# Feed-forward with expert routing, causal linear attention, then the feed-forward again

A Trainium2 kernel in raw Bass, and a series of changes to it. Each change is traced through the code, then its result is given.

The kernel keeps `X` in SBUF as 32 tiles of 128 rows and passes over it three times: `ffn(0)`, `attention()` and `ffn(1)`. Each pass runs eight blocks of four tiles, with even and odd blocks taken from the two batch entries, and the attention step `t` prepares block `n + 1` while it finishes the chunks of block `n`. In attention PE forms products of fp16 high and low parts, ACT makes the high parts, DVE masks the scores and updates `X`, and Pool makes further low parts, adds the bias and keeps the running state `zst`. Block preparation shares PSUM banks 6 and 7, the scores use banks 0 to 3, and the outputs, state and projection use banks 4 and 5. Each engine has its own instruction stream, and only counting semaphores order one stream against another.

## The inputs

The reference program's inputs, by name, type and shape:

~~~text
L0_attn_x: float32 [2, 2048, 256]
L0_attn_Wq: float32 [256, 256]
L0_attn_bq: float32 [256]
L0_attn_Wk: float32 [256, 256]
L0_attn_bk: float32 [256]
L0_attn_Wv: float32 [256, 256]
L0_attn_bv: float32 [256]
L0_attn_Wo: float32 [256, 256]
L0_attn_bo: float32 [256]
L0_ffn_router_w: float32 [4, 256]
L0_ffn_rn_g: float32 [256]
L0_ffn_rn_b: float32 [256]
L0_ffn_w1: float32 [4, 256, 512]
L0_ffn_ln_g: float32 [4, 512]
L0_ffn_ln_b: float32 [4, 512]
L0_ffn_w2: float32 [4, 512, 256]
L0_ffn_on_g: float32 [256]
L0_ffn_on_b: float32 [256]
~~~

## The kernel

This version passes the check below. Parts that the changes do not touch are left out, as marked.

~~~python
from contextlib import ExitStack
import concourse.bass as bass
from concourse import mybir
ALU = mybir.AluOpType
ACT = mybir.ActivationFunctionType
AX = mybir.AxisListType
F32 = mybir.dt.float32
F16 = mybir.dt.float16
U32 = mybir.dt.uint32
RMAX = bass.bass_isa.ReduceOp.max
P = 128
EPS = 1e-5
EPS_GATE = 1e-8
EXPONENT = 0x7F800000
TINY = 2.0 ** -40
TINY_ATT = 2.0 ** -16
S_SHIFT = 2.0 ** -19
STD_SHIFT = 64.0
def macaron_kernel(nc, x, Wq, bq, Wk, bk, Wv, bv, Wo, bo, router_w, rn_g, rn_b, w1, ln_g, ln_b, w2, on_g, on_b, out):
    NB, T, D = x.shape
    E, _, H = w1.shape
    NT = NB * T // P
    KC = D // P
    HC = H // P
    TB = 4
    BT = TB * P
    NBLK = NT // TB
    NSTD = 3 * E
    NU = TB * E // 2
    NA = E * HC
    NO = E * TB
    HD = 16
    HPC = P // HD
    NG = D // HD // 4
    NX = 16 * HPC
    x_t = x.rearrange("b (n p) d -> p (b n) d", p=P)
    out_t = out.rearrange("b (n p) d -> p (b n) d", p=P)
    with ExitStack() as ctx:
        def sb(name, shape, dt=F32):
            return ctx.enter_context(nc.sbuf_tensor(name, shape, dt))
        def sem(name):
            return ctx.enter_context(nc.semaphore(name))
        bank = [ctx.enter_context(nc.psum_tensor(f"bank{i}", [P, 512], F32)) for i in range(8)]
        X = sb("X", [P, NT, D])
# ... lines 45 to 119 left out
        NMX = 7
# ... lines 121 to 197 left out
        (a_zero, a_mask, a_w, a_wh, a_wl, a_qk, a_qf, a_qh, a_kh, a_qp, a_kl, a_kt, a_kth, a_ktl, a_v, a_vf,
         a_vh, a_vl, a_xb, a_s, a_sm, a_sh, a_sl, a_y, a_ysb, a_yt, a_ytc, a_wo, a_x, a_dz, a_dzm, a_z) = (
            sem("a_" + n) for n in (
            "queries_cleared", "masks", "weights_T_psum", "weights_high", "weights_low", "qk_psum", "qk_copied",
            "q_high", "k_high", "q_parts", "k_parts", "ktok_psum", "ktok_high", "ktok_low", "v_psum",
            "v_copied", "v_high", "v_low", "bias_added", "scores_psum", "scores_masked", "scores_high", "scores_low",
            "y_psum", "y_copied", "yT_psum", "yT_copied", "proj_psum", "x_updated", "kv_psum", "kv_masked",
# ... lines 205 to 209 left out
        def wait(eng, s, value):
            if isinstance(value, int) and value <= 0:
                return
            eng.wait_ge(s, value)
        def tile0(n, n0, par):
            return (n - par - n0) * (TB // 2) + par * (NT // 2)
        class Steps:
            def __init__(self, eng, s, at=0):
                self.eng, self.s, self.at = eng, s, at
            def __call__(self, ins):
                ins.then_inc(self.s, 1)
                self.at = self.at + 1
                self.eng.wait_ge(self.s, self.at)
        def blocks(eng, n0, body):
            body(n0, 0, False)
            body(n0 + 1, 1, False)
            with eng.Fori(n0 // 2 + 1, (n0 + NBLK) // 2 - 1, 1) as pair:
                body(2 * pair, 0, False)
                body(2 * pair + 1, 1, False)
            body(n0 + NBLK - 2, 0, False)
            return body(n0 + NBLK - 1, 1, True)
        @block.sync
        def _(sp):
# ... lines 233 to 242 left out
            def expand(n):
                wait(sp, a_qp, n + 1)
                for half in range(2):
                    cols = slice(half * BT // 2, (half + 1) * BT // 2)
                    wait(sp, a_s, NG * TB * (n - 1) + NG * 2 * (half + 1))
                    for j in range(HPC):
                        rows = slice(j * HD, (j + 1) * HD)
# ... lines 250 to 254 left out
            def store(n):
                for par in range(2):
                    sp.wait_ge(s_x, TB * (n + par + 1))
                    t0 = tile0(n + par, NBLK, par)
                    sp.dma_start(out_t[:, bass.ds(t0, TB), :], X[:, bass.ds(t0, TB), :]).then_inc(s_out, 16)
# ... lines 260 to 263 left out
        def _(pool):
# ... lines 265 to 293 left out
            def bc(a):
                return a.unsqueeze(2).to_broadcast([P, TB, E])
            def norm_factors(stats, f, at, done):
                me, qe, mo, qo = (stats[:, :, k] for k in (1, 2, 4, 5))
                pool.tensor_tensor(f[:, 0], me, mo, ALU.add)
                pool.tensor_tensor(f[:, 1], me, mo, ALU.subtract)
                at(pool.tensor_tensor(f[:, 2], qe, qo, ALU.add))
                pool.tensor_tensor(f[:, 3], f[:, 0], half_, ALU.mult)
# ... lines 302 to 309 left out
            def rs(g, at, router):
                wait(pool, s_mv, g + 1)
                wait(pool, s_h, g)
                norm_factors(xst, xf, at, s_rs)
                if not router:
                    return
                at(pool.tensor_tensor(r2a[:, :], xf[:, 8], xrs, ALU.mult))
                at(pool.tensor_tensor(r2b[:, :], r2a[:, :], xrs, ALU.mult))
                at(pool.tensor_tensor(r2c[:, :], r2b[:, :], eps_, ALU.add))
                at(pool.tensor_tensor(r2d[:, :], r2c[:, :], nhalf[:, :, 0], ALU.pow))
                at(pool.tensor_tensor(r2[:, :], r2d[:, :], qri.to_broadcast([P, TB]), ALU.mult))
            def logits(n, at):
                wait(pool, s_lg, n + 1)
                at(pool.tensor_tensor(lga[:, :, :], lsb[:, :, 0:E], lsb[:, :, E:2 * E], ALU.add))
                at(pool.tensor_tensor(lgb[:, :, :], lga[:, :, :], bc(r2[:, :]), ALU.mult))
                pool.tensor_tensor(lgc[:, :, :], lgb[:, :, :], routc[:, :].unsqueeze(1).to_broadcast([P, TB, E]),
                                   ALU.add).then_inc(s_lgl, 1)
            def less_max(n, at):
                wait(pool, s_lmax, n + 1)
                pool.tensor_tensor(lgd[:, :, :], lgc[:, :, :], bc(lmax[:, :]), ALU.subtract).then_inc(s_lgm, 1)
            def std(n, at):
                wait(pool, s_vare, n + 1)
                wait(pool, s_s12, n)
                wait(pool, s_coef, n)
                at(pool.tensor_tensor(sd[:, :, :], vare[:, :, :], phalf[:, :, :], ALU.pow))
                pool.tensor_tensor(sds[:, :, :], sd[:, :, :], inv_std[:, :, :], ALU.mult).then_inc(s_sd, 1)
                pool.tensor_tensor(rsd[:, :, :], vare[:, :, :], nhalf[:, :, :], ALU.pow).then_inc(s_rsd, 1)
            def post_stats(n, at):
                wait(pool, s_amv, n + 1)
                wait(pool, s_z, TB * n)
                norm_factors(ast, af, at, s_ars)
            def post(n, par, f, at):
                for t in range(TB):
                    xt = X[:, tile0(n, f * NBLK, par) + t, :]
                    wait(pool, s_z, TB * n + (t + 1))
                    at(pool.tensor_tensor(z[:, t, :], z[:, t, :], ong[:, :], ALU.mult))
                    at(pool.tensor_tensor(z[:, t, :], z[:, t, :], onb[:, :], ALU.add))
                    pool.tensor_tensor(xt, xt, z[:, t, :], ALU.add).then_inc(s_x, 1)
            def ffn(f):
# ... lines 349 to 359 left out
                def body(n, par, last):
                    first = isinstance(n, int) and n == n0
                    at = Steps(pool, pool_done, start if first else (n - n0) * per + (start - n_post))
                    if not first:
# ... lines 364 to 368 left out
                    if not last:
                        logits(n + 1, at)
                        less_max(n + 1, at)
                        std(n + 1, at)
                    if f == 0 and first:
                        pool.wait_ge(p_gl, E + 1)
                        pool.wait_ge(p_g, E)
                        pool.memset(qx.rearrange("p a b c d -> p (a b c d)").bitcast(F32), 0.0).then_inc(a_zero, 1)
                    return at
                at = blocks(pool, n0, body)
                post_stats(n0 + NBLK - 1, at)
                post(n0 + NBLK - 1, 1, f, at)
                step.at = at.at
            def attention():
                pool.wait_ge(s_x, TB * NBLK)
                pool.memset(zst, 0.0).then_inc(a_mask, 1)
                pool.wait_ge(a_mask, 1)
                def add_bias(n, par):
                    t0 = tile0(n, 0, par)
                    wait(pool, s_h, n + (NBLK + 1))
                    xt = X[:, bass.ds(t0, TB), :]
                    pool.tensor_tensor(xt, xt, boB[:, :].unsqueeze(1).to_broadcast([P, TB, D]),
                                       ALU.add).then_inc(a_xb, 1)
                def value_low(n, par):
                    wait(pool, a_vh, n + 1)
                    pool.tensor_tensor(vtok[:, par, 1], vf, vtok[:, par, 0], ALU.subtract).then_inc(a_vl, 1)
                def score_low(c, cp, g):
                    wait(pool, a_sh, NG * c + (g + 1))
                    wait(pool, a_y, c - 1)
                    pool.tensor_tensor(shl[:, cp, 1, g], sm[:, g], shl[:, cp, 0, g], ALU.subtract).then_inc(a_sl, 1)
                def add_state(c, par):
                    wait(pool, a_dzm, c + 1)
                    wait(pool, a_y, c + 1)
                    pool.tensor_tensor(zst[:, par], zst[:, par], dz, ALU.add).then_inc(a_z, 1)
                at = Steps(pool, pool_done, step.at)
                rs(NBLK, at, False)
                add_bias(0, 0)
                value_low(0, 0)
                for g in range(NG):
                    score_low(0, 0, g)
                start = at.at
                per = 7
                def body(n, par, last):
                    at = Steps(pool, pool_done, n * per + start)
                    for t in range(TB):
                        c = n * TB + t
                        if t == 0 and not last:
                            rs(n + (NBLK + 1), at, False)
                        if not (last and t == TB - 1):
                            for g in range(NG):
                                score_low(c + 1, (t + 1) % 2, g)
                        add_state(c, par)
                        if t == 1 and not last:
                            add_bias(n + 1, 1 - par)
                        if t == 2 and not last:
                            value_low(n + 1, 1 - par)
                    return at
                at = blocks(pool, 0, body)
                step.at = at.at
            ffn(0)
            attention()
            pool.wait_ge(a_x, TB * NBLK)
            ffn(1)
        @block.vector
        def _(dve):
            step = Steps(dve, dve_done)
            dve.wait_ge(l_w1, 16 * E)
            w1v = w1r[:, :, :, :].rearrange("p e c n -> p (e c) n")
            step(dve.tensor_reduce(rsum[:, :], w1v, AX.X, ALU.add))
            step(dve.tensor_scalar(rmean[:, :], rsum[:, :], 1.0 / H, None, ALU.mult))
            for k in range(E * KC):
                last = dve.tensor_scalar(w1v[:, k, :], w1v[:, k, :], rmean[:, k:k + 1], None, ALU.subtract)
            last.then_inc(p_c, 1)
            dve.wait_ge(p_c, 1)
# ... lines 443 to 494 left out
            step(dve.scalar_tensor_tensor(out=routw[:, :, E:2 * E], in0=rwg[:, :, :], scalar=qr,
                                          in1=routw[:, :, 0:E], op0=ALU.mult, op1=ALU.subtract))
            step(dve.tensor_scalar(beth[:, :], betr[:, :], bscale[0:NSTD], None, ALU.mult))
            step(dve.scalar_tensor_tensor(out=betl[:, :], in0=betr[:, :], scalar=bscale[0:NSTD], in1=beth[:, :],
                                          op0=ALU.mult, op1=ALU.subtract))
            step(dve.tensor_tensor(pick[:, 0:E], identf[0:NSTD, 0:E], identf[0:NSTD, E:2 * E], ALU.add))
            step(dve.tensor_reduce(pick[:, E:E + 1], pick[:, 0:E], AX.X, ALU.add))
# ... lines 502 to 513 left out
            for e in range(E):
                dve.wait_ge(p_hi, e + 1)
                dve.scalar_tensor_tensor(out=w1l[:, e].rearrange("p c n -> p (c n)"),
                                         in0=w1g[:, e].rearrange("p c n -> p (c n)"), scalar=q1,
                                         in1=w1h[:, e].rearrange("p c n -> p (c n)"),
                                         op0=ALU.mult, op1=ALU.subtract)
                dve.wait_ge(p_gh, e + 1)
                dve.scalar_tensor_tensor(out=graml[:, :, e, :],
                                         in0=bank[4 + e % 2][:, :].rearrange("p (c n) -> p c n", c=KC),
                                         scalar=1.0 / H, in1=gramh[:, :, e, :],
                                         op0=ALU.mult, op1=ALU.subtract).then_inc(p_gl, 1)
            for e in range(E):
                dve.wait_ge(p_hi, E + e + 1)
                last = dve.scalar_tensor_tensor(out=w2l[:, e].rearrange("p c n -> p (c n)"),
                                                in0=w2r[:, e].rearrange("p c n -> p (c n)"), scalar=q2,
                                                in1=w2h[:, e].rearrange("p c n -> p (c n)"),
                                                op0=ALU.mult, op1=ALU.subtract)
            last.then_inc(p_gl, 1)
            for k in range(3):
                dve.wait_ge(a_wh, k + 1)
                dve.scalar_tensor_tensor(out=wTl[:, k].rearrange("p c n -> p (c n)"), in0=bank[k][:, :], scalar=qa,
                                         in1=wTh[:, k].rearrange("p c n -> p (c n)"),
                                         op0=ALU.mult, op1=ALU.subtract).then_inc(a_wl, 1)
            dve.wait_ge(l_x, 16 * NBLK)
            def x_stats(g, t0):
                wait(dve, s_rs, g)
                for t in range(TB):
                    last = dve.bn_stats(xst[:, t, :], X[:, t0 + t, :])
                last.then_inc(s_mv, 1)
            def hT_low(g, par):
                for c in range(KC):
                    wait(dve, s_hTh, KC * g + (c + 1))
                    dve.tensor_tensor(hTl[:, par, c, :], bank[6 + c][:, :], hTh[:, par, c, :],
                                      ALU.subtract).then_inc(s_hTl, 1)
            def h_twice(n):
                wait(dve, s_hr, n + 1)
                wait(dve, s_var, NU * n)
                dve.scalar_tensor_tensor(out=h2.rearrange("p t d -> p (t d)"),
                                         in0=h[:, :, :].rearrange("p t d -> p (t d)"), scalar=2.0,
                                         in1=hr.rearrange("p t d -> p (t d)"),
                                         op0=ALU.mult, op1=ALU.subtract).then_inc(s_h2, 1)
            def logits_copy(n):
                wait(dve, s_L, n + 1)
                wait(dve, s_lgl, n)
                dve.tensor_copy(lsb[:, :, :].rearrange("p t e -> p (t e)"),
                                bank[6][:, 0:TB * 2 * E]).then_inc(s_lg, 1)
            def logits_max(n):
                wait(dve, s_lgl, n + 1)
                wait(dve, s_lgm, n)
                dve.tensor_reduce(lmax[:, :], lgc[:, :, :], AX.X, ALU.max).then_inc(s_lmax, 1)
# ... lines 564 to 575 left out
            def std_parts(n, at):
                wait(dve, s_sd, n + 1)
                wait(dve, s_ST, n)
                at(dve.tensor_copy(s12[:, :, 0:E], sds[:, :, :]))
                dve.tensor_tensor(s12[:, :, E:2 * E], sds[:, :, :], s12[:, :, 0:E], ALU.subtract)
                dve.tensor_copy(s12[:, :, 2 * E:3 * E], s12[:, :, 0:E]).then_inc(s_s12, 1)
            def relu_low(n, e, m):
# ... lines 583 to 586 left out
                dve.scalar_tensor_tensor(out=Rl[:, e % 2, m, :], in0=bank[m][:, :], scalar=0.0,
                                         in1=Rh[:, e % 2, m, :], op0=ALU.max, op1=ALU.subtract).then_inc(s_Rl, 1)
            def accumulate(n, par, e, t):
                o = e * TB + t
# ... lines 591 to 602 left out
            def acc_stats(n):
                wait(dve, s_acc, NO * (n + 1))
                wait(dve, s_ars, n)
                for t in range(TB):
                    last = dve.bn_stats(ast[:, t, :], acc[:, t, :])
                last.then_inc(s_amv, 1)
            def guard(n):
                wait(dve, s_var, NU * n + NU)
                wait(dve, s_rsd, n)
                dve.tensor_scalar(vare[:, :, :], var[:, :, :], 0.0, epsq, ALU.max, ALU.add).then_inc(s_vare, 1)
# ... lines 613 to 638 left out
            def ffn(f):
# ... lines 640 to 642 left out
                x_stats(g0, 0)
                hT_low(g0, 0)
                h_twice(n0)
                logits_copy(n0)
# ... lines 647 to 657 left out
                def body(n, par, last):
                    first = isinstance(n, int) and n == n0
                    at = Steps(dve, dve_done, start if first else (n - n0) * per + start)
                    if not first:
# ... lines 662 to 668 left out
                    if not last:
                        hT_low(n + (1 + g0 - n0), 1 - par)
                        h_twice(n + 1)
                    for t in range(TB):
# ... lines 673 to 689 left out
                    for t in range(TB):
                        accumulate(n, par, 2, t)
                        if t == 1 and not last:
                            std_parts(n + 1, at)
                    for t in range(TB):
                        accumulate(n, par, 3, t)
                        if t == 0 and not last:
                            choose(n + 1, at)
                        if t == 1 and not last:
                            weigh(n + 1, 1 - par, at)
                    return at
                at = blocks(dve, n0, body)
                acc_stats(n0 + NBLK - 1)
                step.at = at.at
            def attention():
                dve.wait_ge(s_x, TB * NBLK)
                def qk_low(n, par):
                    wait(dve, a_qh, n + 1)
                    for half in range(2):
                        wait(dve, a_qx[half], NX * n)
                    dve.tensor_tensor(qp[:, :, 1], qf[:, par], qp[:, :, 0], ALU.subtract).then_inc(a_qp, 1)
                    wait(dve, a_kh, n + 1)
                    dve.tensor_tensor(kp[:, par, :, 1], kf, kp[:, par, :, 0], ALU.subtract).then_inc(a_kl, 1)
                def ktok_low(n, par):
                    for j in range(2):
                        wait(dve, a_kth, 2 * n + (j + 1))
                        rows = slice(2 * j, 2 * j + 2)
                        dve.tensor_tensor(ktok[:, par, 1, rows].rearrange("p t d -> p (t d)"), bank[6 + j][:, :],
                                          ktok[:, par, 0, rows].rearrange("p t d -> p (t d)"),
                                          ALU.subtract).then_inc(a_ktl, 1)
                def values(n):
                    wait(dve, a_kt, 2 * n + 2)
                    wait(dve, a_kl, n + 1)
                    for j in range(2):
                        wait(dve, a_v, 2 * n + (j + 1))
                        dve.scalar_tensor_tensor(out=vf[:, 2 * j:2 * j + 2],
                                                 in0=bank[6 + j][:, :].rearrange("p (t d) -> p t d", t=2), scalar=aev,
                                                 in1=bvB[:, :].unsqueeze(1).to_broadcast([P, 2, D]),
                                                 op0=ALU.mult, op1=ALU.add).then_inc(a_vf, 1)
                def mask_scores(c, g):
                    wait(dve, a_s, NG * c + (g + 1))
                    wait(dve, a_sl, NG * (c - 1) + (g + 1))
                    dve.scalar_tensor_tensor(out=sm[:, g], in0=bank[g][:, :].rearrange("p (j t) -> p j t", j=4),
                                             scalar=S_SHIFT, in1=causal[:, :].unsqueeze(1).to_broadcast([P, 4, P]),
                                             op0=ALU.mult, op1=ALU.mult).then_inc(a_sm, 1)
                def update_x(c, tile):
                    wait(dve, a_wo, c + 1)
                    dve.tensor_tensor(X[:, tile, :], bank[5][:, 0:D], X[:, tile, :], ALU.add).then_inc(a_x, 1)
                def mask_kv(c):
                    wait(dve, a_dz, c + 1)
                    wait(dve, a_z, c)
                    dve.scalar_tensor_tensor(out=dz, in0=bank[5][:, 0:D].rearrange("p (c v) -> p c v", c=KC),
                                             scalar=S_SHIFT, in1=sameh[:, :].unsqueeze(1).to_broadcast([P, KC, P]),
                                             op0=ALU.mult, op1=ALU.mult).then_inc(a_dzm, 1)
                x_stats(NBLK, 0)
                hT_low(NBLK, 0)
                qk_low(0, 0)
                ktok_low(0, 0)
                values(0)
                for g in range(NG):
                    mask_scores(0, g)
                def body(n, par, last):
                    for t in range(TB):
                        c = n * TB + t
                        if t == 0 and not last:
                            x_stats(n + (NBLK + 1), tile0(n + 1, 0, 1 - par))
                        if not (last and t == TB - 1):
                            mask_scores(c + 1, 0)
                            mask_scores(c + 1, 1)
                        if t > 0:
                            if t == 1:
                                wait(dve, a_xb, n + 1)
                            update_x(c - 1, tile0(n, 0, par) + (t - 1))
                        elif not (isinstance(n, int) and n == 0):
                            update_x(c - 1, tile0(n - 1, 0, 1 - par) + (TB - 1))
                        if not (last and t == TB - 1):
                            mask_scores(c + 1, 2)
                            mask_scores(c + 1, 3)
                        if not last:
                            if t == 0:
                                hT_low(n + (NBLK + 1), 1 - par)
                            if t == 1:
                                qk_low(n + 1, 1 - par)
                            if t == 2:
                                ktok_low(n + 1, 1 - par)
                                values(n + 1)
                        mask_kv(c)
                blocks(dve, 0, body)
                update_x(TB * NBLK - 1, NT - 1)
            ffn(0)
            attention()
            dve.wait_ge(a_x, TB * NBLK)
            ffn(1)
        @block.scalar
        def _(act):
            act.dma_start(gamB[:, :, :].rearrange("p e n -> p (e n)"),
                          ln_g.rearrange("(a e) n -> a (e n)", a=1).to_broadcast([P, E * H])).then_inc(l_gam, 16)
            act.dma_start(rw[:, :], router_w).then_inc(l_rw, 16)
# ... lines 788 to 797 left out
            for e in range(E):
                for b in range(2):
                    act.wait_ge(p_wt, 2 * e + b + 1)
                    if e >= 2 and b == 0:
                        act.wait_ge(p_g, e - 1)
                    act.activation(w1T[:, e % 2, 2 * b:2 * b + 2, :].rearrange("p c n -> p (c n)"),
# ... lines 804 to 818 left out
            def h_rows(g, t0, used):
                wait(act, s_rs, g + 1)
                wait(act, s_T, KC * g)
                wait(act, s_h2, used)
                for t in range(TB):
                    last = act.activation(h[:, t, :], X[:, t0 + t, :], ACT.Identity,
                                          bias=xnr[:, t:t + 1], scale=xrs[:, t:t + 1])
                last.then_inc(s_h, 1)
            def h_round(g):
                act.wait_ge(s_h, g + 1)
                act.activation(hr.rearrange("p t d -> p (t d)"), h[:, :, :].rearrange("p t d -> p (t d)"),
                               ACT.Copy).then_inc(s_hr, 1)
            def hT_high(g, par):
                for c in range(KC):
                    wait(act, s_T, KC * g + (c + 1))
                    act.activation(hTh[:, par, c, :], bank[6 + c][:, :], ACT.Copy).then_inc(s_hTh, 1)
            def exps(n):
                wait(act, s_lgm, n + 1)
                wait(act, s_coef, n)
                act.activation(ex[:, :, :], lgd[:, :, :], ACT.Exp).then_inc(s_E, 1)
            def std_T(n, par):
                wait(act, s_ST, n + 1)
                act.activation(sdT[:, par, :], bank[7][0:NSTD, 0:BT // 2].bitcast(F16), ACT.Copy).then_inc(s_sdT, 1)
            def relu_high(n, e, m):
                a = e * HC + m
                wait(act, s_A, NA * n + (a + 1))
                if m == 0:
                    wait(act, s_O, NO * n + (e * TB - TB))
                act.activation(Rh[:, e % 2, m, :], bank[m][:, :], ACT.Relu).then_inc(s_Rh, 1)
            def z_rows(n):
                for t in range(TB):
                    wait(act, s_ars, n + 1)
                    wait(act, s_x, TB * (n - 1) + (t + 1))
                    act.activation(z[:, t, :], acc[:, t, :], ACT.Identity,
                                   bias=anr[:, t:t + 1], scale=ars[:, t:t + 1]).then_inc(s_z, 1)
            def ffn(f):
# ... lines 855 to 857 left out
                h_round(2 * n0)
                hT_high(2 * n0, 0)
                exps(n0)
                std_T(n0, 0)
                def body(n, par, last):
                    for m in range(HC):
                        relu_high(n, 0, m)
                    if not (isinstance(n, int) and n == n0):
                        z_rows(n - 1)
                    if not last:
# ... lines 868 to 871 left out
                    if not last:
                        wait(act, s_A, NA * n)
                        hT_high(n + dg, 1 - par)
                    for m in range(HC):
                        relu_high(n, 2, m)
# ... lines 877 to 879 left out
                        relu_high(n, 3, m)
                    if not last:
                        std_T(n + 1, 1 - par)
                blocks(act, n0, body)
                z_rows(n0 + NBLK - 1)
            def attention():
                act.wait_ge(s_x, TB * NBLK)
                def qk_copy(n, par):
                    for k, dst in ((0, qf[:, par]), (1, kf)):
                        if k == 1:
                            wait(act, a_vl, n)
                        for c in range(KC):
                            wait(act, a_qk, 4 * n + (2 * k + c + 1))
                            act.activation(dst[:, c], bank[6 + c][:, :], ACT.Identity, bias=bqk[:, k, c:c + 1],
                                           scale=aev).then_inc(a_qf, 1)
                    for half in range(2):
                        wait(act, a_qx[half], NX * n)
                    wait(act, a_qf, 4 * n + 4)
                    act.activation(qp[:, :, 0], qf[:, par], ACT.Copy).then_inc(a_qh, 1)
                    act.activation(kp[:, par, :, 0], kf, ACT.Copy).then_inc(a_kh, 1)
                def ktok_high(n, par):
                    for j in range(2):
                        wait(act, a_kt, 2 * n + (j + 1))
                        act.activation(ktok[:, par, 0, 2 * j:2 * j + 2].rearrange("p t d -> p (t d)"),
                                       bank[6 + j][:, :], ACT.Copy).then_inc(a_kth, 1)
                def value_high(n, par):
                    wait(act, a_vf, 2 * n + 2)
                    act.activation(vtok[:, par, 0], vf, ACT.Copy).then_inc(a_vh, 1)
                def score_high(c, cp, g):
                    wait(act, a_sm, NG * c + (g + 1))
                    wait(act, a_y, c - 1)
                    act.activation(shl[:, cp, 0, g], sm[:, g], ACT.Copy).then_inc(a_sh, 1)
                def y_copy(c):
                    wait(act, a_y, c + 1)
                    wait(act, a_yt, c)
                    act.activation(ysb, bank[4][:, 0:D], ACT.Copy, scale=iys).then_inc(a_ysb, 1)
                def yT_copy(c):
                    wait(act, a_yt, c + 1)
                    wait(act, a_wo, c)
                    act.activation(yT, bank[4][:, 0:D].rearrange("p (c t) -> p c t", c=KC),
                                   ACT.Copy).then_inc(a_ytc, 1)
                h_rows(NBLK, 0, NBLK)
                hT_high(NBLK, 0)
                qk_copy(0, 0)
                ktok_high(0, 0)
                value_high(0, 0)
                for g in range(NG):
                    score_high(0, 0, g)
                def body(n, par, last):
                    for t in range(TB):
                        c = n * TB + t
                        if t > 0 or not (isinstance(n, int) and n == 0):
                            yT_copy(c - 1)
                        if t == 0 and not last:
                            h_rows(n + (NBLK + 1), tile0(n + 1, 0, 1 - par), NBLK)
                        if not (last and t == TB - 1):
                            for g in range(NG):
                                score_high(c + 1, (t + 1) % 2, g)
                        if not last:
                            if t == 0:
                                hT_high(n + (NBLK + 1), 1 - par)
                            if t == 1:
                                qk_copy(n + 1, 1 - par)
                            if t == 2:
                                ktok_high(n + 1, 1 - par)
                                value_high(n + 1, 1 - par)
                        y_copy(c)
                blocks(act, 0, body)
                yT_copy(TB * NBLK - 1)
            ffn(0)
            attention()
            act.wait_ge(a_x, TB * NBLK)
            ffn(1)
        @block.tensor
        def _(pe):
            pe.wait_ge(p_id, 1)
            pe.wait_ge(l_rw, 48)
            for c in range(KC):
                last = pe.transpose(bank[6][:, c * E:(c + 1) * E], rw[:, c * P:(c + 1) * P], identf[0:E, 0:E])
            last.then_inc(p_rt, 1)
            pe.wait_ge(p_rc, 1)
# ... lines 961 to 994 left out
            def h_T(g):
                wait(pe, s_h, g + 1)
                for c in range(KC):
                    for t in range(TB):
                        last = pe.transpose(bank[6 + c][:, t * P:(t + 1) * P], h[:, t, c * P:(c + 1) * P], identf[:, :])
                    last.then_inc(s_T, 1)
# ... lines 1001 to 1010 left out
            def gram(n, par, j):
# ... lines 1012 to 1016 left out
                for c in range(KC):
                    for part, g in enumerate((gramh, graml)):
                        last = pe.matmul(bank[7 - j % 2][:, :], hTh[:, par, c, t * P:(t + 1) * P],
                                         g[:, c, e0:e0 + 2, :].rearrange("p e n -> p (e n)"),
                                         start=(c == 0 and part == 0), stop=(c == KC - 1 and part == 1))
                last.then_inc(s_U, 1)
            def std_rows(n):
                wait(pe, s_s12, n + 1)
                o = bank[7][0:NSTD, 0:BT // 2].bitcast(F16)
                for t in range(TB):
                    last = pe.transpose(o[:, t * P:(t + 1) * P], s12[:, t, :], ident16[:, :])
                last.then_inc(s_ST, 1)
# ... lines 1029 to 1052 left out
            def ffn(f):
# ... lines 1054 to 1060 left out
                def body(n, par, last):
# ... lines 1062 to 1085 left out
                    for t in range(TB):
                        layer2(n, 3, t)
                        if t == 0 and not last:
                            std_rows(n + 1)
                blocks(pe, n0, body)
            def attention():
                pe.wait_ge(s_x, TB * NBLK)
                def split_product(o, lhs, rhs, start, stop, **kw):
                    (lh, ll), (rh, rl) = lhs, rhs
                    pe.matmul(o, lh, rh, start=start, stop=False, **kw)
                    pe.matmul(o, lh, rl, start=False, stop=False, **kw)
                    return pe.matmul(o, ll, rh, start=False, stop=stop, **kw)
                def rows_T(n):
                    wait(pe, a_vf, 2 * n)
                    h_T(n + NBLK)
                def queries_keys(n, par):
                    for k in range(2):
                        for m in range(KC):
                            if k == 0:
                                wait(pe, s_hTl, KC * n + (KC * NBLK + m + 1))
                                if m == 0:
                                    wait(pe, s_hTl, KC * n + (KC * NBLK + KC))
                            else:
                                wait(pe, a_qf, 4 * n + (m + 1))
                            cols = slice(m * P, (m + 1) * P)
                            for c in range(KC):
                                last = split_product(bank[6 + m][:, :],
                                                     (wTh[:, k, c, cols], wTl[:, k, c, cols]),
                                                     (hTh[:, par, c, :], hTl[:, par, c, :]),
                                                     c == 0, c == KC - 1)
                            last.then_inc(a_qk, 1)
                def keys_T(n):
                    wait(pe, a_qf, 4 * n + 4)
                    for j in range(2):
                        for t in range(2 * j, 2 * j + 2):
                            for m in range(KC):
                                last = pe.transpose(bank[6 + j][:, (t % 2) * D + m * P:(t % 2) * D + (m + 1) * P],
                                                    kf[:, m, t * P:(t + 1) * P], identf[:, :])
                        last.then_inc(a_kt, 1)
                def values(n, par):
                    for j in range(2):
                        wait(pe, a_ktl, 2 * n + (j + 1))
                        for t in range(2 * j, 2 * j + 2):
                            rows = slice(t * P, (t + 1) * P)
                            for c in range(KC):
                                last = split_product(bank[6 + j][:, (t % 2) * D:(t % 2 + 1) * D],
                                                     (hTh[:, par, c, rows], hTl[:, par, c, rows]),
                                                     (wTh[:, 2, c, :], wTl[:, 2, c, :]),
                                                     c == 0, c == KC - 1)
                        last.then_inc(a_v, 1)
                def scores(c, n, par, t, g):
                    if g == 0:
                        if t == 0:
                            wait(pe, a_kl, n + 1)
                        if t % 2 == 0:
                            wait(pe, a_qx[t // 2], NX * n + NX)
                    wait(pe, a_sm, NG * (c - 1) + (g + 1))
                    m, j0 = g // 2, 4 * (g % 2)
                    cols = slice(t * P, (t + 1) * P)
                    split_product(bank[g][:, :].rearrange("p (j t) -> p j t", j=4),
                                  (kp[:, par, m, 0, cols], kp[:, par, m, 1, cols]),
                                  (qx[:, j0:j0 + 4, m, 0, cols], qx[:, j0:j0 + 4, m, 1, cols]),
                                  True, True).then_inc(a_s, 1)
                def outputs(c, n, par, t):
# ... lines 1150 to 1152 left out
                    for m in range(KC):
                        pe.matmul(bank[4][:, m * P:(m + 1) * P], qf[:, par, m, cols], zst[:, par, m, :],
                                  start=(m == 0), stop=False, skip_group_check=True)
                    wait(pe, a_sl, NG * c + NG)
                    if t == 0:
                        wait(pe, a_vl, n + 1)
                    for hd in range(4 * NG):
                        vs = slice(hd * HD, (hd + 1) * HD)
                        g, j = hd // 4, hd % 4
                        last = split_product(bank[4][:, vs], (shl[:, t % 2, 0, g, j], shl[:, t % 2, 1, g, j]),
                                             (vtok[:, par, 0, t, vs], vtok[:, par, 1, t, vs]),
                                             False, hd == 4 * NG - 1, skip_group_check=True)
                    last.then_inc(a_y, 1)
                def keys_values(c, par, t):
                    wait(pe, a_x, c)
                    for m in range(KC):
                        cols = slice(m * P, (m + 1) * P)
                        last = split_product(bank[5][:, cols], (ktok[:, par, 0, t, cols], ktok[:, par, 1, t, cols]),
                                             (vtok[:, par, 0, t, cols], vtok[:, par, 1, t, cols]),
                                             True, True)
                    last.then_inc(a_dz, 1)
                def y_T(c):
                    wait(pe, a_ysb, c + 1)
                    for m in range(KC):
                        last = pe.transpose(bank[4][:, m * P:(m + 1) * P], ysb[:, m * P:(m + 1) * P], identf[:, :])
                    last.then_inc(a_yt, 1)
                def project(c):
                    wait(pe, a_ytc, c + 1)
                    wait(pe, a_dzm, c + 1)
                    for m in range(KC):
                        last = pe.matmul(bank[5][:, 0:D], yT[:, m, :], woT[:, m, :], start=(m == 0), stop=(m == KC - 1))
                    last.then_inc(a_wo, 1)
                rows_T(0)
                queries_keys(0, 0)
                keys_T(0)
                values(0, 0)
                for g in range(NG):
                    scores(0, 0, 0, 0, g)
                def body(n, par, last):
                    for t in range(TB):
                        c = n * TB + t
                        first = t == 0 and isinstance(n, int) and n == 0
                        more = not (last and t == TB - 1)
                        nn, np_ = (n, par) if t < TB - 1 else (n + 1, 1 - par)
                        if not first:
                            y_T(c - 1)
                        for g in range(NG // 2):
                            if more:
                                scores(c + 1, nn, np_, (t + 1) % TB, g)
                        if not first:
                            project(c - 1)
                        for g in range(NG // 2, NG):
                            if more:
                                scores(c + 1, nn, np_, (t + 1) % TB, g)
                        if not last:
                            if t == 0:
                                rows_T(n + 1)
                            if t == 1:
                                queries_keys(n + 1, 1 - par)
                            if t == 2:
                                keys_T(n + 1)
                                values(n + 1, 1 - par)
                        outputs(c, n, par, t)
                        keys_values(c, par, t)
                blocks(pe, 0, body)
                y_T(TB * NBLK - 1)
                project(TB * NBLK - 1)
            ffn(0)
            attention()
            pe.wait_ge(a_x, TB * NBLK)
            ffn(1)
_INS = ['L0_attn_x', 'L0_attn_Wq', 'L0_attn_bq', 'L0_attn_Wk', 'L0_attn_bk', 'L0_attn_Wv', 'L0_attn_bv', 'L0_attn_Wo',
        'L0_attn_bo', 'L0_ffn_router_w', 'L0_ffn_rn_g', 'L0_ffn_rn_b', 'L0_ffn_w1', 'L0_ffn_ln_g', 'L0_ffn_ln_b',
        'L0_ffn_w2', 'L0_ffn_on_g', 'L0_ffn_on_b']
_OUTS = [((2, 2048, 256), 'float32')]
def kernel(**inputs):
# ... lines 1229 to 1234 left out
    for name in _INS:
        a = _np.ascontiguousarray(inputs[name])
        arrays[f"in_{name}_dram"] = a
        args.append(nc.dram_tensor(f"in_{name}_dram", a.shape, _mybir.dt.from_np(a.dtype), kind="ExternalInput").ap())
    for i, (shape, dtype) in enumerate(_OUTS):
        dt = _mybir.dt.from_np(_np.dtype(dtype))
        args.append(nc.dram_tensor(f"out_{i}_dram", shape, dt, kind="ExternalOutput").ap())
# ... lines 1242 to 1245 left out
~~~

## The check

Each version is built for the chip and then run in the instruction-level simulator with its race detector on. The run must end, and the outputs must be finite and agree with the reference within bounds. A version can fail by a data race (a PSUM bank conflict among them), a semaphore race, a deadlock, NaN or inf, wrong values, a read of memory that it has not written, or a refusal by the build. The simulator fills memory that was never written with NaN and refuses most reads of bytes that still belong to an earlier tile.

## Change 1, to the kernel above

This one passes the check and is taken as given; some later changes start from it.

~~~diff
--- before.py
+++ after.py
@@ -389,6 +389,9 @@
                     xt = X[:, bass.ds(t0, TB), :]
                     pool.tensor_tensor(xt, xt, boB[:, :].unsqueeze(1).to_broadcast([P, TB, D]),
                                        ALU.add).then_inc(a_xb, 1)
+                def key_low(n, par):
+                    wait(pool, a_kh, n + 1)
+                    pool.tensor_tensor(kp[:, par, :, 1], kf, kp[:, par, :, 0], ALU.subtract).then_inc(a_kl, 1)
                 def value_low(n, par):
                     wait(pool, a_vh, n + 1)
                     pool.tensor_tensor(vtok[:, par, 1], vf, vtok[:, par, 0], ALU.subtract).then_inc(a_vl, 1)
~~~

## Change 2, on top of change 1

~~~diff
--- before.py
+++ after.py
@@ -406,6 +406,7 @@
                 at = Steps(pool, pool_done, step.at)
                 rs(NBLK, at, False)
                 add_bias(0, 0)
+                key_low(0, 0)
                 value_low(0, 0)
                 for g in range(NG):
                     score_low(0, 0, g)
@@ -417,14 +418,16 @@
                         c = n * TB + t
                         if t == 0 and not last:
                             rs(n + (NBLK + 1), at, False)
+                        if t == 2 and not last:
+                            key_low(n + 1, 1 - par)
+                        if t == 3 and not last:
+                            value_low(n + 1, 1 - par)
                         if not (last and t == TB - 1):
                             for g in range(NG):
                                 score_low(c + 1, (t + 1) % 2, g)
-                        add_state(c, par)
                         if t == 1 and not last:
                             add_bias(n + 1, 1 - par)
-                        if t == 2 and not last:
-                            value_low(n + 1, 1 - par)
+                        add_state(c, par)
                     return at
                 at = blocks(pool, 0, body)
                 step.at = at.at
@@ -706,7 +709,7 @@
                 step.at = at.at
             def attention():
                 dve.wait_ge(s_x, TB * NBLK)
-                def qk_low(n, par):
+                def query_low(n, par):
                     wait(dve, a_qh, n + 1)
                     for half in range(2):
                         wait(dve, a_qx[half], NX * n)
@@ -746,7 +749,7 @@
                                              op0=ALU.mult, op1=ALU.mult).then_inc(a_dzm, 1)
                 x_stats(NBLK, 0)
                 hT_low(NBLK, 0)
-                qk_low(0, 0)
+                query_low(0, 0)
                 ktok_low(0, 0)
                 values(0)
                 for g in range(NG):
@@ -756,6 +759,10 @@
                         c = n * TB + t
                         if t == 0 and not last:
                             x_stats(n + (NBLK + 1), tile0(n + 1, 0, 1 - par))
+                        if t == 1 and not last:
+                            hT_low(n + (NBLK + 1), 1 - par)
+                        if t == 2 and not last:
+                            query_low(n + 1, 1 - par)
                         if not (last and t == TB - 1):
                             mask_scores(c + 1, 0)
                             mask_scores(c + 1, 1)
@@ -769,10 +776,6 @@
                             mask_scores(c + 1, 2)
                             mask_scores(c + 1, 3)
                         if not last:
-                            if t == 0:
-                                hT_low(n + (NBLK + 1), 1 - par)
-                            if t == 1:
-                                qk_low(n + 1, 1 - par)
                             if t == 2:
                                 ktok_low(n + 1, 1 - par)
                                 values(n + 1)
@@ -895,6 +898,7 @@
                             wait(act, a_qk, 4 * n + (2 * k + c + 1))
                             act.activation(dst[:, c], bank[6 + c][:, :], ACT.Identity, bias=bqk[:, k, c:c + 1],
                                            scale=aev).then_inc(a_qf, 1)
+                def qk_high(n, par):
                     for half in range(2):
                         wait(act, a_qx[half], NX * n)
                     wait(act, a_qf, 4 * n + 4)
@@ -924,6 +928,7 @@
                 h_rows(NBLK, 0, NBLK)
                 hT_high(NBLK, 0)
                 qk_copy(0, 0)
+                qk_high(0, 0)
                 ktok_high(0, 0)
                 value_high(0, 0)
                 for g in range(NG):
@@ -935,17 +940,19 @@
                             yT_copy(c - 1)
                         if t == 0 and not last:
                             h_rows(n + (NBLK + 1), tile0(n + 1, 0, 1 - par), NBLK)
+                        if t == 1 and not last:
+                            hT_high(n + (NBLK + 1), 1 - par)
+                        if t == 2 and not last:
+                            qk_high(n + 1, 1 - par)
+                        if t == 3 and not last:
+                            value_high(n + 1, 1 - par)
                         if not (last and t == TB - 1):
                             for g in range(NG):
                                 score_high(c + 1, (t + 1) % 2, g)
-                        if not last:
-                            if t == 0:
-                                hT_high(n + (NBLK + 1), 1 - par)
-                            if t == 1:
-                                qk_copy(n + 1, 1 - par)
-                            if t == 2:
-                                ktok_high(n + 1, 1 - par)
-                                value_high(n + 1, 1 - par)
+                        if t == 1 and not last:
+                            qk_copy(n + 1, 1 - par)
+                        if t == 2 and not last:
+                            ktok_high(n + 1, 1 - par)
                         y_copy(c)
                 blocks(act, 0, body)
                 yT_copy(TB * NBLK - 1)
@@ -1199,6 +1206,8 @@
                         nn, np_ = (n, par) if t < TB - 1 else (n + 1, 1 - par)
                         if not first:
                             y_T(c - 1)
+                        if t == 1 and not last:
+                            rows_T(n + 1)
                         for g in range(NG // 2):
                             if more:
                                 scores(c + 1, nn, np_, (t + 1) % TB, g)
@@ -1208,8 +1217,6 @@
                             if more:
                                 scores(c + 1, nn, np_, (t + 1) % TB, g)
                         if not last:
-                            if t == 0:
-                                rows_T(n + 1)
                             if t == 1:
                                 queries_keys(n + 1, 1 - par)
                             if t == 2:
~~~

The change calls `key_low` on Pool, renames DVE's `qk_low` to `query_low`, splits `qk_high` from `qk_copy`, and moves block-preparation steps to other token steps on all four engines. Two things are to be checked: whether `a_kl` rises once per block, with one engine writing the low half of `kp`, and whether the reordered `rows_T`, `hT_high` and `hT_low` can each start without a wait cycle.

DVE's `query_low` is the old `qk_low` with a new `def` line. Its body still ends in `dve.tensor_tensor(kp[:, par, :, 1], kf, kp[:, par, :, 0], ALU.subtract).then_inc(a_kl, 1)`. Pool's prologue now calls `key_low(0, 0)`, which writes the same `kp[:, 0, :, 1]`. Both writes wait for `a_kh` to reach 1, raised once by ACT's `qk_high(0, 0)`. Pool's earlier waits, on `s_mv` and `s_h`, cover `x_stats` and `h_rows`, which precede DVE's subtraction. Before its subtraction DVE waits on nothing that Pool raises in or after `key_low(0, 0)`. The two writes are unordered.

The count is a second fault: `a_kl` rises twice per block, so block 1's `wait(pe, a_kl, n + 1)` asks for 2 and can pass on block 0's pair. The unordered writes come first, in the prologue.

The reordering closes no circle. ACT's `t == 0` step reaches `y_copy` without needing `rows_T(n + 1)`; then `y_T`, `rows_T`, `hT_high` and `hT_low` follow one another at `t == 1`. What breaks is the low half of `kp`, a data race between Pool and DVE.

Verdict: it fails with a data race.

Result: the version failed with a data race.

~~~text
RaceCondition: Single-core race (core 0)
WRITE(area) without proper synchronization with prior op WRITE(area) which is DVE instruction #838, but this WRITE is only synchronized with DVE instructions through #836.
Prior Instruction I-3906 : DVE TensorTensor wait:S[a_k_high]>=1 out=[dt.float16@area_set+8704:[[51712, 128], [1024, 2], [1, 512]]] in=[dt.float32@area_set+2048:[[25856, 128], [1, 1024]], dt.float16@area_set+8192:[[51712, 128], [1024, 2], [1, 512]]] op=AluOpType.subtract  update:S[a_k_parts]++1
Current Instruction I-1036 :  PL TensorTensor wait:S[a_k_high]>=1 out=[dt.float16@area_set+8704:[[51712, 128], [1024, 2], [1, 512]]] in=[dt.float32@area_set+2048:[[25856, 128], [1, 1024]], dt.float16@area_set+8192:[[51712, 128], [1024, 2], [1, 512]]] op=AluOpType.subtract  update:S[a_k_parts]++1
~~~

## Change 3, to the kernel above

~~~diff
--- before.py
+++ after.py
@@ -1196,6 +1196,8 @@
                         nn, np_ = (n, par) if t < TB - 1 else (n + 1, 1 - par)
                         if not first:
                             y_T(c - 1)
+                        if t == 1 and not last:
+                            rows_T(n + 1)
                         for g in range(NG // 2):
                             if more:
                                 scores(c + 1, nn, np_, (t + 1) % TB, g)
@@ -1205,8 +1207,6 @@
                             if more:
                                 scores(c + 1, nn, np_, (t + 1) % TB, g)
                         if not last:
-                            if t == 0:
-                                rows_T(n + 1)
                             if t == 1:
                                 queries_keys(n + 1, 1 - par)
                             if t == 2:
~~~

The change moves PE's `rows_T(n + 1)` from behind the scores of step `t == 0` to step `t == 1`, after `y_T(c - 1)` and before the scores. Two things are to be checked: whether ACT's `hT_high`, `y_copy` and PE's `y_T`, `rows_T` wait on one another without a cycle, and whether banks 6 and 7 are free when `rows_T` writes them.

ACT's step `t == 0` runs `h_rows`, four `score_high` calls, then `hT_high(n + (NBLK + 1), 1 - par)`, and ends with `y_copy(c)`. For `n = 0` the transpose group is 9, so `wait(act, s_T, KC * g + (c + 1))` asks for 19. The prologue's `hT_high(NBLK, 0)` used counts 17 and 18, so 19 is the first increment of `rows_T(1)`. PE now issues that call in step 1, behind `y_T(0)`.

`y_T(0)` waits for `a_ysb` to reach 1. Only `y_copy(0)` raises it, and ACT's in-order stream holds `y_copy(0)` behind `hT_high`. So ACT waits for PE with `s_T` at 18, and PE waits for ACT with `a_ysb` at 0. Neither can move.

The banks are not the trouble. `rows_T(1)` waits for `a_vf` to reach 2, the two increments of DVE's `values(0)`, which are the last reads of banks 6 and 7. The wait cycle stops PE before that line, and the kernel deadlocks.

Verdict: it deadlocks.

Result: the version deadlocked.

~~~text
DeadlockException: Deadlock detected!
simulate(): machine quiescent with 16 timeline(s) still parked — deadlock:
  Core 0: PE waits for ACT, ACT waits for PE.
  The program has branches, so an instruction said to be still to come may never run.
  Core 0: PE is stuck at I-10921 (Matmult, kernel.py:1177): a_y_copied (Sem178) is 0 and must be >= 1. ACT I-6686 (Activation, kernel.py:9
~~~

## Change 4, on top of change 1

~~~diff
--- before.py
+++ after.py
@@ -406,6 +406,7 @@
                 at = Steps(pool, pool_done, step.at)
                 rs(NBLK, at, False)
                 add_bias(0, 0)
+                key_low(0, 0)
                 value_low(0, 0)
                 for g in range(NG):
                     score_low(0, 0, g)
@@ -417,14 +418,16 @@
                         c = n * TB + t
                         if t == 0 and not last:
                             rs(n + (NBLK + 1), at, False)
+                        if t == 2 and not last:
+                            key_low(n + 1, 1 - par)
+                        if t == 3 and not last:
+                            value_low(n + 1, 1 - par)
                         if not (last and t == TB - 1):
                             for g in range(NG):
                                 score_low(c + 1, (t + 1) % 2, g)
-                        add_state(c, par)
                         if t == 1 and not last:
                             add_bias(n + 1, 1 - par)
-                        if t == 2 and not last:
-                            value_low(n + 1, 1 - par)
+                        add_state(c, par)
                     return at
                 at = blocks(pool, 0, body)
                 step.at = at.at
@@ -706,13 +709,11 @@
                 step.at = at.at
             def attention():
                 dve.wait_ge(s_x, TB * NBLK)
-                def qk_low(n, par):
+                def query_low(n, par):
                     wait(dve, a_qh, n + 1)
                     for half in range(2):
                         wait(dve, a_qx[half], NX * n)
                     dve.tensor_tensor(qp[:, :, 1], qf[:, par], qp[:, :, 0], ALU.subtract).then_inc(a_qp, 1)
-                    wait(dve, a_kh, n + 1)
-                    dve.tensor_tensor(kp[:, par, :, 1], kf, kp[:, par, :, 0], ALU.subtract).then_inc(a_kl, 1)
                 def ktok_low(n, par):
                     for j in range(2):
                         wait(dve, a_kth, 2 * n + (j + 1))
@@ -746,7 +747,7 @@
                                              op0=ALU.mult, op1=ALU.mult).then_inc(a_dzm, 1)
                 x_stats(NBLK, 0)
                 hT_low(NBLK, 0)
-                qk_low(0, 0)
+                query_low(0, 0)
                 ktok_low(0, 0)
                 values(0)
                 for g in range(NG):
@@ -756,6 +757,10 @@
                         c = n * TB + t
                         if t == 0 and not last:
                             x_stats(n + (NBLK + 1), tile0(n + 1, 0, 1 - par))
+                        if t == 1 and not last:
+                            hT_low(n + (NBLK + 1), 1 - par)
+                        if t == 2 and not last:
+                            query_low(n + 1, 1 - par)
                         if not (last and t == TB - 1):
                             mask_scores(c + 1, 0)
                             mask_scores(c + 1, 1)
@@ -769,10 +774,6 @@
                             mask_scores(c + 1, 2)
                             mask_scores(c + 1, 3)
                         if not last:
-                            if t == 0:
-                                hT_low(n + (NBLK + 1), 1 - par)
-                            if t == 1:
-                                qk_low(n + 1, 1 - par)
                             if t == 2:
                                 ktok_low(n + 1, 1 - par)
                                 values(n + 1)
@@ -895,6 +896,7 @@
                             wait(act, a_qk, 4 * n + (2 * k + c + 1))
                             act.activation(dst[:, c], bank[6 + c][:, :], ACT.Identity, bias=bqk[:, k, c:c + 1],
                                            scale=aev).then_inc(a_qf, 1)
+                def qk_high(n, par):
                     for half in range(2):
                         wait(act, a_qx[half], NX * n)
                     wait(act, a_qf, 4 * n + 4)
@@ -924,6 +926,7 @@
                 h_rows(NBLK, 0, NBLK)
                 hT_high(NBLK, 0)
                 qk_copy(0, 0)
+                qk_high(0, 0)
                 ktok_high(0, 0)
                 value_high(0, 0)
                 for g in range(NG):
@@ -935,17 +938,19 @@
                             yT_copy(c - 1)
                         if t == 0 and not last:
                             h_rows(n + (NBLK + 1), tile0(n + 1, 0, 1 - par), NBLK)
+                        if t == 1 and not last:
+                            hT_high(n + (NBLK + 1), 1 - par)
+                        if t == 2 and not last:
+                            qk_high(n + 1, 1 - par)
+                        if t == 3 and not last:
+                            value_high(n + 1, 1 - par)
                         if not (last and t == TB - 1):
                             for g in range(NG):
                                 score_high(c + 1, (t + 1) % 2, g)
-                        if not last:
-                            if t == 0:
-                                hT_high(n + (NBLK + 1), 1 - par)
-                            if t == 1:
-                                qk_copy(n + 1, 1 - par)
-                            if t == 2:
-                                ktok_high(n + 1, 1 - par)
-                                value_high(n + 1, 1 - par)
+                        if t == 1 and not last:
+                            qk_copy(n + 1, 1 - par)
+                        if t == 2 and not last:
+                            ktok_high(n + 1, 1 - par)
                         y_copy(c)
                 blocks(act, 0, body)
                 yT_copy(TB * NBLK - 1)
~~~

The change moves the key's low part from DVE to `key_low` on Pool, splits `qk_high` from `qk_copy`, and reorders block-preparation steps on Pool, DVE and ACT. Two things are to be checked: whether `kf` stays intact until Pool's `key_low` has read it, and whether the new orders, with PE's `rows_T` still at `t == 0`, leave every engine's waits satisfiable.

`kf` is written by ACT's `qk_copy` for `k == 1` and read by `qk_high`, PE's `keys_T` and Pool's `key_low`. Its rewrite for block `n + 1` waits for `a_vl` to reach `n + 1`. Pool queues `key_low` before `value_low` in the prologue and at steps 2 and 3. The Trainium skill's "GPSIMD Engine Reference" says an instruction completes when all eight cores are done, and each core takes its share in order. So `value_low`'s increment proves that `key_low` has read `kf`. DVE's `values` writes `vf` only after `wait(dve, a_kl, n + 1)`, and `key_low` is now the sole increment, one per block.

`rows_T(n + 1)` at `t == 0` needs `s_h` from ACT's `h_rows` in that step. At `t == 1` `hT_high`, then `hT_low`, then `queries_keys` pass in turn. At `t == 2` `qk_high` precedes `score_high`, so `query_low` and `key_low` get `a_qh` and `a_kh`. At `t == 3` `value_high` has `a_vf` from step 2, and `scores` first asks for the new `a_kl`. Every wait is met by a call already reachable.

Verdict: it passes the check.

Result: the version passed the check.

## Change 5, on top of change 4

~~~diff
--- before.py
+++ after.py
@@ -1204,6 +1204,8 @@
                         nn, np_ = (n, par) if t < TB - 1 else (n + 1, 1 - par)
                         if not first:
                             y_T(c - 1)
+                        if t == 1 and not last:
+                            rows_T(n + 1)
                         for g in range(NG // 2):
                             if more:
                                 scores(c + 1, nn, np_, (t + 1) % TB, g)
@@ -1213,8 +1215,6 @@
                             if more:
                                 scores(c + 1, nn, np_, (t + 1) % TB, g)
                         if not last:
-                            if t == 0:
-                                rows_T(n + 1)
                             if t == 1:
                                 queries_keys(n + 1, 1 - par)
                             if t == 2:
~~~

The change moves PE's `rows_T(n + 1)` from behind the scores of step `t == 0` to step `t == 1`, between `y_T(c - 1)` and the scores. Two things are to be checked: whether `hT_high` and `hT_low` at `t == 1` can get `s_T` and `s_hTh` without a wait cycle through `y_T`, and whether `rows_T` writes banks 6 and 7 only after their last readers.

ACT's step `t == 0` holds `yT_copy`, `h_rows`, four `score_high` calls and `y_copy`. For `n = 0`, `h_rows` asks `s_T` for 18, which the prologue's `rows_T(0)` gave, so nothing there needs `rows_T(1)`. `y_copy(0)` therefore raises `a_ysb` to 1 and `y_T(0)` passes. `rows_T(1)` then finds `s_h` at 10 from that `h_rows` and raises `s_T` to 19 and 20. ACT's `hT_high` stands at `t == 1`, behind only `yT_copy(0)`, whose `a_yt` came from `y_T(0)`. DVE's `hT_low` follows it. PE's step-1 scores wait for `a_sm` of chunk 1, raised in DVE's step 0, and `project(0)` waits for `yT_copy(0)` and for step 0's `mask_kv(0)`, so PE reaches `queries_keys`. The chain runs one way.

Banks 6 and 7 are last read by DVE's `values(n)`, which raises `a_vf` twice per block. `rows_T(n + 1)` executes `wait(pe, a_vf, 2 * n)` with `n + 1`, asking for `2n + 2`, so both reads have completed. Afterwards `queries_keys` waits for both `s_hTl` increments, and each `hT_low` read itself waits for `s_hTh`. Both readers finish before the banks are overwritten.

Verdict: it passes the check.

Result: the version passed the check.

## Change 6, on top of change 4

~~~diff
--- before.py
+++ after.py
@@ -938,19 +938,17 @@
                             yT_copy(c - 1)
                         if t == 0 and not last:
                             h_rows(n + (NBLK + 1), tile0(n + 1, 0, 1 - par), NBLK)
-                        if t == 1 and not last:
-                            hT_high(n + (NBLK + 1), 1 - par)
-                        if t == 2 and not last:
-                            qk_high(n + 1, 1 - par)
-                        if t == 3 and not last:
-                            value_high(n + 1, 1 - par)
                         if not (last and t == TB - 1):
                             for g in range(NG):
                                 score_high(c + 1, (t + 1) % 2, g)
-                        if t == 1 and not last:
-                            qk_copy(n + 1, 1 - par)
-                        if t == 2 and not last:
-                            ktok_high(n + 1, 1 - par)
+                        if not last:
+                            if t == 0:
+                                hT_high(n + (NBLK + 1), 1 - par)
+                            if t == 1:
+                                qk_copy(n + 1, 1 - par)
+                            if t == 2:
+                                ktok_high(n + 1, 1 - par)
+                                value_high(n + 1, 1 - par)
                         y_copy(c)
                 blocks(act, 0, body)
                 yT_copy(TB * NBLK - 1)
@@ -1204,6 +1202,8 @@
                         nn, np_ = (n, par) if t < TB - 1 else (n + 1, 1 - par)
                         if not first:
                             y_T(c - 1)
+                        if t == 1 and not last:
+                            rows_T(n + 1)
                         for g in range(NG // 2):
                             if more:
                                 scores(c + 1, nn, np_, (t + 1) % TB, g)
@@ -1213,8 +1213,6 @@
                             if more:
                                 scores(c + 1, nn, np_, (t + 1) % TB, g)
                         if not last:
-                            if t == 0:
-                                rows_T(n + 1)
                             if t == 1:
                                 queries_keys(n + 1, 1 - par)
                             if t == 2:
~~~

The change puts ACT's `hT_high` and `value_high` back after the `score_high` loop, with `hT_high` at `t == 0`, and moves PE's `rows_T(n + 1)` to `t == 1` after `y_T(c - 1)`. Two things are to be checked: whether every block's `qp`, `kp` high parts and `a_qh`, `a_kh` are still produced, and whether `hT_high`, `y_copy`, `y_T` and `rows_T` form no wait cycle.

`qk_high` is the only function that writes `qp[:, :, 0]` and `kp[:, par, :, 0]`, and the diff leaves one call of it, `qk_high(0, 0)` in the prologue. `a_qh` and `a_kh` therefore stop at 1, while `query_low(1, 1)` and `key_low(1, 1)` at `t == 2` ask for 2. That is a fault for block 1, but the engines stop sooner.

ACT's step 0 now runs `hT_high(n + (NBLK + 1), 1 - par)` before `y_copy(c)`. With `n = 0` it asks for `s_T` at 19, where the prologue left 18. The next increment belongs to `rows_T(1)`, which PE issues in step 1 behind `y_T(0)`. `y_T(0)` waits for `a_ysb` to reach 1, raised only by `y_copy(0)`, which stands behind `hT_high` on ACT.

So ACT waits for PE and PE for ACT. DVE's `hT_low` at `t == 1` then lacks `s_hTh`, and Pool's `score_low(2, 0, 0)` lacks `a_sh`, so neither reaches its `t == 2` wait. The wait cycle is met first, and the kernel deadlocks.

Verdict: it deadlocks.

Result: the version deadlocked.

~~~text
DeadlockException: Deadlock detected!
simulate(): machine quiescent with 15 timeline(s) still parked — deadlock:
  Core 0: ACT waits for PE, PE waits for ACT.
  The program has branches, so an instruction said to be still to come may never run.
  Core 0: ACT is stuck at I-6682 (Activation, kernel.py:838): hT_psum (Sem125) is 18 and must be >= 19. PE I-10899 (Matmult, kernel.py:1005) would add 1, but comes 6 instructions after I-10892, where PE is stuck; 21 more instructions would add to it.
  Core 0: PE is stuck at I-10892 (Matmult,
~~~

## Change 7, to the kernel above

~~~diff
--- before.py
+++ after.py
@@ -708,8 +708,6 @@
                     for half in range(2):
                         wait(dve, a_qx[half], NX * n)
                     dve.tensor_tensor(qp[:, :, 1], qf[:, par], qp[:, :, 0], ALU.subtract).then_inc(a_qp, 1)
-                    wait(dve, a_kh, n + 1)
-                    dve.tensor_tensor(kp[:, par, :, 1], kf, kp[:, par, :, 0], ALU.subtract).then_inc(a_kl, 1)
                 def ktok_low(n, par):
                     for j in range(2):
                         wait(dve, a_kth, 2 * n + (j + 1))
@@ -726,9 +724,13 @@
                                                  in0=bank[6 + j][:, :].rearrange("p (t d) -> p t d", t=2), scalar=aev,
                                                  in1=bvB[:, :].unsqueeze(1).to_broadcast([P, 2, D]),
                                                  op0=ALU.mult, op1=ALU.add).then_inc(a_vf, 1)
+                def value_low(n, par):
+                    wait(dve, a_vh, n + 1)
+                    dve.tensor_tensor(vtok[:, par, 1], vf, vtok[:, par, 0], ALU.subtract).then_inc(a_vl, 1)
                 def mask_scores(c, g):
                     wait(dve, a_s, NG * c + (g + 1))
-                    wait(dve, a_sl, NG * (c - 1) + (g + 1))
+                    if g < NG - 1:
+                        wait(dve, a_sl, (NG - 1) * (c - 1) + (g + 1))
                     dve.scalar_tensor_tensor(out=sm[:, g], in0=bank[g][:, :].rearrange("p (j t) -> p j t", j=4),
                                              scalar=S_SHIFT, in1=causal[:, :].unsqueeze(1).to_broadcast([P, 4, P]),
                                              op0=ALU.mult, op1=ALU.mult).then_inc(a_sm, 1)
~~~

The change removes the key's low-part subtraction from DVE's `qk_low`, defines a DVE `value_low`, and makes `mask_scores` wait on `a_sl` only for `g < NG - 1`, counting `NG - 1` per chunk. Two things are to be checked: whether some engine still writes the low half of `kp` and raises `a_kl`, and whether each `sm[:, g]` is overwritten only after Pool's `score_low` has read it.

In the kernel this diff starts from, DVE's `qk_low` holds the only printed increment of `a_kl`, on the line that writes `kp[:, par, :, 1]`. The diff deletes that line and gives the work to no other engine; Pool's functions are untouched. `a_kl` stays at 0. PE's prologue ends with `scores(0, 0, 0, 0, g)`, and for `g == 0`, `t == 0` it runs `wait(pe, a_kl, n + 1)`, asking for 1. PE parks there. DVE parks in `values(0)` at `wait(dve, a_kl, n + 1)`, so `a_vf` never reaches the 2 that ACT's `value_high(0, 0)` wants, and Pool's `value_low(0, 0)` lacks `a_vh`.

The `sm` guard is a second fault. `score_low` raises `a_sl` four times per chunk. `mask_scores(2, 0)` must follow the fifth increment but asks for 3 × 1 + 1 = 4, and `g = 3` has no wait on `a_sl` at all. No `mask_scores` call is reached, because DVE is parked before the first. The new DVE `value_low` is never called. The missing `a_kl` increment decides: the kernel deadlocks.

Verdict: it deadlocks.

Result: the version deadlocked.

~~~text
DeadlockException: Deadlock detected!
simulate(): machine quiescent with 15 timeline(s) still parked — deadlock:
  The program has branches, so an instruction said to be still to come may never run.
  Core 0: PE is stuck at I-10842 (EventSemaphore, just before kernel.py:1097): a_k_parts (Sem164) is 0 and must be >= 1. Nothing found on this core adds to it.
  Core 0: D
~~~
